# Normed causal attention, then three trees of leaf MLPs merged by attention

A Trainium2 kernel in raw Bass, and a series of changes to it. Each change is traced through the code, then its result is given.

Sixteen batches of 256 tokens pass through a software pipeline of 19 steps, in which every engine runs its own program and only semaphores order one engine against another. PE does projections, scores and transposes into PSUM, scalar and vector empty the banks, and vector also allocates, for each tree, a row of `xs_dram` to every token. Sync clears the pages of `xs_dram` by DMA, and gpsimd scatters the normalised rows, held in the ring `xn2s` and for the last batch in `vp[0]`, into them by indirect DMA. After the pipeline sync loads the pages four at a time, the leaf MLPs run on them, and their outputs in `ys_dram` are gathered back into token order for a last attention and the final sum.

## The inputs

The reference program's inputs, by name, type and shape:

~~~text
x: float32 [16, 256, 256]
ctx_1024: float32 [16, 256, 256]
L0_xattn_w_q: float32 [256, 256]
L0_xattn_w_k: float32 [256, 256]
L0_xattn_w_v: float32 [256, 256]
L0_xattn_w_o: float32 [256, 256]
L0_ffn_q_node_w: float32 [15, 256]
L0_ffn_q_node_b: float32 [15]
L0_ffn_q_w1: float32 [16, 256, 64]
L0_ffn_q_b1: float32 [16, 64]
L0_ffn_q_w2: float32 [16, 64, 256]
L0_ffn_q_b2: float32 [16, 256]
L0_ffn_k_node_w: float32 [15, 256]
L0_ffn_k_node_b: float32 [15]
L0_ffn_k_w1: float32 [16, 256, 64]
L0_ffn_k_b1: float32 [16, 64]
L0_ffn_k_w2: float32 [16, 64, 256]
L0_ffn_k_b2: float32 [16, 256]
L0_ffn_v_node_w: float32 [15, 256]
L0_ffn_v_node_b: float32 [15]
L0_ffn_v_w1: float32 [16, 256, 64]
L0_ffn_v_b1: float32 [16, 64]
L0_ffn_v_w2: float32 [16, 64, 256]
L0_ffn_v_b2: float32 [16, 256]
~~~

## The kernel

This version passes the check below. Parts that the changes do not touch are left out, as marked.

~~~python
from contextlib import ExitStack
import concourse.bass as bass
import numpy as np
from concourse import mybir
FP, BF, FR, I32 = mybir.dt.float32, mybir.dt.bfloat16, mybir.dt.float32r, mybir.dt.int32
ALU, ACT, AX = mybir.AluOpType, mybir.ActivationFunctionType, mybir.AxisListType
P = 128
NB, S, D = 16, 256, 256
T = S // P
C = D // P
NH = 16
DK = D // NH
HQ = 32 // DK
PARTS = 4
KS = PARTS * DK
TREES, LEAVES, NODES, HID = 3, 16, 15, 64
TL = TREES * LEAVES
RUN = P
NTOK = NB * S
BLOCKS = (NTOK - LEAVES) // RUN + LEAVES
BLOCKS += -BLOCKS % 8
ROWS = BLOCKS * RUN
EPS = 1e-5
WIDE = 3
Q_FACTOR = (2.0 ** 126, 2.0 ** 80, 2.0 ** 34), (2.0 ** -12, 2.0 ** -58, 2.0 ** -104)
K_FACTOR = (-2.0 ** -103, -2.0 ** -57, -2.0 ** -11), (-2.0 ** 35, -2.0 ** 81, -2.0 ** 127)
KN = KS + (P + WIDE - 1) // WIDE
KM = KN + 2
SC = DK ** -0.5
SC2 = D ** -0.5
PAIRS = NH // 2
STACKS = 4
QP, KP = 3, 2
UNLOADS = 16 * (QP + KP)
LAG = 3
RING = 3
SLOTS = 0, 1, 2, 4, 5, 6
NAL = 25
PIECES = 4
FIRST = 8
U = 4
UP = 8
KB = 13
XB = 8
QB = XB // 2
AHEAD = 2
TABLE2 = 3, 7
PAIRB = BLOCKS // 2
QUADB = BLOCKS // 4
W2, B1 = C * HID, C * HID + D
WROW = B1 + 1
def build(nc, x, ctxT, wqT, wkT, wvT, woT, nodeT, nodeb, leafw1, leafw2, out):
    ctx = ExitStack()
    scope = ExitStack()
    with ctx:
        def sb(name, shape, dt=FP, at=ctx):
            return at.enter_context(nc.sbuf_tensor(name, shape, dt))
        def sem(name):
            return ctx.enter_context(nc.semaphore(name))
        def sems(name, n=2):
            return [sem(f"{name}{i}") for i in range(n)]
        xs_dram = [nc.dram_tensor(f"xs_dram{t}", [ROWS, D], FP, kind="Internal").ap() for t in range(TREES)]
        parts_dram = [nc.dram_tensor(f"parts_dram{i}", [2, C, QP, P, S], FP, kind="Internal").ap() for i in range(2)]
        ys_dram = [nc.dram_tensor(f"ys_dram{t}", [ROWS, D], FP, kind="Internal").ap() for t in range(TREES)]
        x1_dram = nc.dram_tensor("x1_dram", [NTOK, D], FP, kind="Internal").ap()
# ... lines 66 to 89 left out
        pairs = [ctx.enter_context(nc.psum_tensor(f"banks{i}", [P, 2, 512], FP)) for i in range(4)]
        banks = [pairs[i // 2][:, i % 2, :] for i in range(8)]
        def at(name, shape, dt=FP):
            return sb(name, shape, dt, scope)
# ... lines 94 to 141 left out
        def carve(n, *shape):
            first = carved[0]
            carved[0] += n
            assert carved[0] <= 2 * LEAVES * WROW
            part = tables[:, first:first + n]
            return part.rearrange("p (t d) -> p t d", t=shape[0]) if shape else part
        vr = [carve(T * D, T) for _ in range(U)]
        qT, kT = ([carve(C * S) for _ in range(2)] for _ in "qk")
        pr = [carve(T * S, T) for _ in range(2)]
        prT = [carve(T * S, T) for _ in range(2)]
        m2, mb2, sum2, rsum2 = ([carve(T) for _ in range(2)] for _ in range(4))
        x1r = [carve(T * D, T) for _ in range(U)]
        res = [carve(T * D, T) for _ in range(U)]
        consts, weights, vp_ones = sem("consts"), sem("weights"), sem("vp_ones")
        ident_ok, ones_ok, wq_in, wk_in = (sem(n) for n in "ident_ok ones_ok wq_in wk_in".split())
        wt_late = sems("wt_late", TREES)
        x_in, c_in, xr_in = sems("x_in"), sems("c_in"), sems("xr_in")
        zeroed_first, zeroed, zeroed_last = sem("zeroed_first"), sems("zeroed"), sem("zeroed_last")
        (stats1, aggr1, var1, rstd1, xn_done, xnT_ps, xnT_sb, q_ps, qh_sb, ql_sb, k_ps, kh_sb, kl_sb,
         v_ps, v_sb, s_ps, max_sb, mT_ps, mh_sb, ml_sb, st_ps, exp_sb, pv_ps, nd_sb, ndT_ps, rden_sb, a_sb, aT_ps, aT_sb,
         wo_ps, x1_sb, stats2, aggr2, var2, rstd2, xn2_sb, xn2T_ps, xn2T_sb, node_ps, sc_sb,
         g_step, lvl2, lvl3, oh_sb, rank_ps, alloc, alloc_const) = (
            sem(n) for n in
            ("stats1 aggr1 var1 rstd1 xn_done xnT_ps xnT_sb q_ps qh_sb ql_sb k_ps kh_sb kl_sb "
             "v_ps v_sb s_ps max_sb mT_ps mh_sb ml_sb st_ps exp_sb pv_ps nd_sb ndT_ps rden_sb a_sb aT_ps aT_sb "
             "wo_ps x1_sb stats2 aggr2 var2 rstd2 xn2_sb xn2T_ps xn2T_sb node_ps sc_sb "
             "g_step lvl2 lvl3 oh_sb rank_ps alloc alloc_const").split())
        stacked = [sems(f"stacked_r{r}_") for r in range(4)]
        unloaded = sems("unloaded")
        passed = sem("passed")
        m_row, k_factor, q_factor = sem("m_row"), sem("k_factor"), sem("q_factor")
# ... lines 173 to 188 left out
        def ge(eng, semaphore, value):
            if not isinstance(value, int) or value > 0:
                eng.wait_ge(semaphore, value)
        def apart(eng):
            eng.sem_inc(passed)
        def pipeline(step):
            for b in range(NB + 3):
                step(b, b // 2, b % 2)
        def zero_from(b):
            return 3 * (b + 2) if b <= 4 else 18 + 2 * (b - 4)
        def by_page(ap):
            return ap.rearrange("(s g) d -> s g d", g=BLOCKS)
        def al(m, k):
            return NAL * m + k
        def scattered(eng, tree, m):
            eng.wait_ge(scat[tree][m % RING], 16 * T * (m // RING + 1))
        def xn2_rows(m):
            if m < NB - 1:
                return xn2s[m % RING]
            return vp[0][:].rearrange("p t h c -> p (t h c)")[:, 0:T * D].rearrange("p (t d) -> p t d", t=T)
        def lag(b):
            return LAG + 1 if b < NB - 1 else LAG
        def st_banks(b, p):
            return S_BANKS if PAIRS * b + p >= PAIRS * (NB - 2) + 5 and p % 2 == 1 else ST_BANKS
        def has(b, k):
            return 0 <= b + k < NB
        def upto(b, k):
            return min(b + k + 1, NB)
        def ge_edge(eng, semaphore, b, k):
            ge(eng, semaphore, upto(b, k))
        NCONST = 3
        WARM, FILL, FILL_K, FILL_X = 36, 6, 24, 8
        IDLE = 14, 24, 30, 8, 16, 70, 90
        NALC = 11
        S_BANKS, ST_BANKS, W_BANKS, G6, G7 = pairs[0], pairs[1], banks[4:6], banks[6], banks[7]
        block = ctx.enter_context(nc.Block())
        @block.sync
        def _(sp):
            def load_x(b, s):
                ge(sp, xn_done, T * (b - 1))
                sp.dma_start(xt[s][:], x[bass.ds(b * S, S), :].rearrange("(t p) d -> p t d", p=P)).then_inc(x_in[s], 16)
            def load_c(b, s):
                ge(sp, v_ps, b - 1)
                sp.dma_start(ct[s][:], ctxT[bass.ds(b * D, D), :].rearrange("(c p) k -> p c k", p=P)).then_inc(c_in[s], 16)
            def load_xr(b, s):
                ge(sp, x1_sb, b - 1)
                sp.dma_start(xr[s][:], x[bass.ds(b * S, S), :].rearrange("(t p) d -> p t d", p=P)).then_inc(xr_in[s], 16)
            def landed(n):
                return 16 * STACKS * n
            def unload(b, n, s, m):
                hi, lo, hi_sem, lo_sem = ((q_hi, q_lo, qh_sb, ql_sb), (k_hi, k_lo, kh_sb, kl_sb))[m]
                if m == 0:
                    for r in range(4):
                        ge(sp, stacked[r][s], landed(n))
                sp.wait_ge(hi_sem, b + 1)
                sp.wait_ge(lo_sem, b + 1)
                for r, part in enumerate((hi, lo, hi) if m == 0 else (hi, lo)):
                    sp.dma_start(parts_dram[s][m, :, r].rearrange("c p k -> p c k"), part[s][:].bitcast(FP)).then_inc(unloaded[s], 16)
            def stack(b, s, r, ms=(0, 1)):
                ge(sp, st_ps, PAIRS * (b - 2) + 2 * r + 2)
                c, par = r // HQ, r % HQ
                hs = slice(4 * r, 4 * r + 4)
                for m, full in enumerate((q4, k4)):
                    src = parts_dram[s][m, c].rearrange("r (d e n) k -> e (r d) (n k)", e=HQ, n=4)[par]
                    if m in ms:
                        for x in range(2):
                            first = x * DK if m == 0 else 0
                            sp.dma_start(full[s][2 * DK * x:2 * DK * (x + 1), hs, :].bitcast(FP).rearrange("p h k -> p (h k)"),
                                         src[first:first + 2 * DK, :]).then_inc(stacked[r][s], 16)
            def zero_pages(b):
                k = 3 if b <= 3 else 2
                done = zeroed_first if b <= 3 else zeroed_last if b >= NB else zeroed[b % 2]
                for tree in range(TREES):
                    sp.dma_start(by_page(xs_dram[tree])[:, zero_from(b):zero_from(b + 1), :],
                                 zero[:, 0:k * D].rearrange("p (r d) -> p r d", d=D)).then_inc(done, 16)
            def load_table(t, k):
                ls = slice(k * LEAVES // PIECES, (k + 1) * LEAVES // PIECES)
                sp.dma_start(wl[t][:, ls, 0:W2], leafw1[t, :, ls, :]).then_inc(wt_late[t], 16)
                for half in (0, HID):
                    sp.dma_start(wl[t][half:half + HID, ls, W2:WROW], leafw2[t, 0:HID, ls, :]).then_inc(wt_late[t], 16)
            def first_weights(k):
                ls = slice(k * LEAVES // FIRST, (k + 1) * LEAVES // FIRST)
                sp.dma_start(wl0[:, ls, 0:W2], leafw1[0, :, ls, :]).then_inc(wt_late[0], 16)
                for half in (0, HID):
                    sp.dma_start(wl0[half:half + HID, ls, W2:WROW], leafw2[0, 0:HID, ls, :]).then_inc(wt_late[0], 16)
# ... lines 274 to 278 left out
            def step(b, n, u):
                if b == NB - 1:
                    sp.wait_ge(ml_sb, b + 1)
                    sp.wait_ge(st_ps, PAIRS * (b - 1))
                    sp.dma_start(q4[u][KN + 1:KM, :, :].bitcast(FP), m_lo[0:NH, :].bitcast(FP)).then_inc(m_row, 16)
                if has(b, 3):
                    load_x(b + 3, 1 - u)
                if has(b, 1):
                    stack(b + 1, 1 - u, 2)
                if has(b, 1):
                    stack(b + 1, 1 - u, 3)
                if has(b, 2):
                    unload(b + 2, n + 1, u, 0)
                if b < NB:
                    zero_pages(b)
                if b == NB - 1:
                    for late in (NB, NB + 1, NB + 2):
                        zero_pages(late)
                if has(b, -1):
                    load_xr(b - 1, 1 - u)
                if has(b, -2):
                    ge(sp, x1_sb, b - 1)
                    sp.dma_start(x1_dram[bass.ds((b - 2) * S, S), :].rearrange("(t p) d -> p t d", p=P),
                                 x1[u][:]).then_inc(x1_out[u], 16)
                if has(b, 2):
                    sp.wait_ge(unloaded[u], UNLOADS * (n + 1) + 16 * QP)
                    unload(b + 2, n + 1, u, 1)
                    stack(b + 2, u, 0, ms=(0,))
                    sp.wait_ge(unloaded[u], UNLOADS * (n + 2))
                    stack(b + 2, u, 0, ms=(1,))
                if has(b, 3):
                    load_c(b + 3, 1 - u)
                if has(b, 2):
                    stack(b + 2, u, 1)
                if 0 <= b - 4 < FIRST:
                    first_weights(b - 4)
                if b >= NB - 1:
                    sp.wait_ge(xn_done, T * NB)
                    sp.wait_ge(v_ps, NB)
                    if b <= NB + 1:
                        sp.wait_ge(st_ps, PAIRS * (NB - 1))
                        for k in range(2):
                            load_table(1 if b <= NB else 2, (b - NB + 1) % 2 * 2 + k)
            def ramp():
                for b in range(2):
                    load_x(b, b)
                    load_c(b, b)
                unload(0, 0, 0, 1)
                load_x(2, 0)
                sp.wait_ge(unloaded[0], 16 * KP)
                for r in range(4):
                    stack(0, 0, r, ms=(1,))
                unload(0, 0, 0, 0)
                sp.wait_ge(unloaded[0], UNLOADS)
                for r in range(2):
                    stack(0, 0, r, ms=(0,))
                unload(1, 0, 1, 1)
                for r in range(2, 4):
                    stack(0, 0, r, ms=(0,))
                sp.wait_ge(unloaded[1], 16 * KP)
                unload(1, 0, 1, 0)
                for r in range(2):
                    stack(1, 1, r, ms=(1,))
                load_c(2, 0)
                sp.wait_ge(unloaded[1], UNLOADS)
                for r in range(2):
                    stack(1, 1, r, ms=(0,))
                sp.wait_ge(consts, NCONST)
                for b in (-2, -1):
                    zero_pages(b)
            ramp()
            pipeline(step)
            for s in range(2):
                sp.wait_ge(x1_out[s], 16 * (NB // 2))
            def quad_rows(ap, q):
                return by_page(ap)[:, 4 * q:4 * q + 4, :]
            def load_quad(q):
                if q % QUADB == 0:
                    for m in range(NB - RING, NB):
                        scattered(sp, q // QUADB, m)
                ge(sp, xbT_ps, q - QB + 1)
                rows = quad_rows(xs_dram[q // QUADB], q % QUADB)
                if q == 0:
                    sp.dma_start(xb[0][:, 0:2, :], rows[:, 0:2, :]).then_inc(xb_first, 16)
                    sp.dma_start(xb[0][:, 2:4, :], rows[:, 2:4, :]).then_inc(xb_in[0], 16)
                else:
                    sp.dma_start(xb[q % QB][:], rows).then_inc(xb_in[q % QB], 16)
            def store_quad(q):
                sp.wait_ge(y_sb, q + 1)
                sp.dma_start(quad_rows(ys_dram[q // QUADB], q % QUADB), yb[q % QB][:]).then_inc(y_out[q % QB], 16)
            sp.wait_ge(zeroed[0], 16 * TREES * 6)
            sp.wait_ge(zeroed[1], 16 * TREES * 6)
            sp.wait_ge(zeroed_last, 16 * TREES * 3)
            for q in range(QB + AHEAD):
                load_quad(q)
            for q in range(TREES * QUADB):
                if q + QB + AHEAD < TREES * QUADB:
                    load_quad(q + QB + AHEAD)
                store_quad(q)
                if q in TABLE2:
                    load_table(2, 2 + TABLE2.index(q))
            def rows(ap, b):
                return ap[bass.ds(b * S, S), :].rearrange("(t p) d -> p t d", p=P)
            def load_x1r(i, u):
                b = i * U + u
                ge(sp, res_sb, T * (b - U + 1))
                sp.dma_start(x1r[u][:], rows(x1_dram, b)).then_inc(x1r_in[u], 16)
            def store_final(i, u):
                b = i * U + u
                sp.wait_ge(res_sb, T * (b + 1))
                sp.dma_start(rows(out, b), res[u][:]).then_inc(r_out[u], 16)
            sp.wait_ge(y_sb, TREES * QUADB)
            for u in range(U):
                load_x1r(0, u)
# ... lines 393 to 401 left out
        def _(pe):
# ... lines 403 to 431 left out
            def weigh(b, u, r):
                c, par = r // HQ, r % HQ
                pe.wait_ge(exp_sb, PAIRS * b + 2 * r + 2)
                if r == 0:
                    pe.wait_ge(v_sb, b + 1)
                if r < HQ:
                    ge(pe, *((a_sb, HQ * (b - 1) + 1) if par == 0 else (aT_sb, b)))
                for kt in range(T):
                    for g in range(4):
                        t = 4 * r + g
                        last = mm(W_BANKS[par][32 * g:32 * g + 32, c * S + kt * P:c * S + S],
                                  vp[u][:, kt, t, :],
                                  pt[:, t, 0:S] if kt == 0 else pt[:, t, S:S + P],
                                  start=(kt == 0), stop=(kt == 1))
                last.then_inc(pv_ps, 1)
            def rows_of(b, par):
                pe.wait_ge(nd_sb, HQ * (b - 1) + par + 1)
# ... lines 449 to 463 left out
            def maxima_T(b, u):
                pe.wait_ge(max_sb, PAIRS * (b + 1))
                ge(pe, xnT_sb, upto(b, 2))
                ge_edge(pe, sc_sb, b, -3)
# ... lines 468 to 470 left out
            def warm(n):
                for _ in range(n):
                    mm(S_BANKS[:, 0, 0:P], onesb[:], onesb[:], start=True, stop=True)
            def step(b, n, u):
                for j in range(PAIRS):
# ... lines 476 to 511 left out
                        rows_of(b, 0)
                    if j == 4 and has(b, -2):
                        pe.wait_ge(xn2_sb, T * (b - 1))
                        if has(b, -3):
                            pe.wait_ge(alloc, al(b - 3, 3))
                        ge_edge(pe, ml_sb, b, 0)
                        for t in range(T):
                            for c in range(C):
                                last = nc.tensor.transpose(G6[:, c * S + t * P:c * S + t * P + P],
                                                           xn2_rows(b - 2)[:, t, c * P:c * P + P], ident[:])
                        last.then_inc(xn2T_ps, 1)
                        if b == NB + 1:
                            warm(IDLE[3])
                    if j == 5 and has(b, -1):
                        rows_of(b, 1)
                        if b == NB:
                            warm(IDLE[0])
                    if j == 5 and has(b, 1):
                        pe.wait_ge(c_in[1 - u], 16 * (n + 1 + u))
# ... lines 531 to 598 left out
            def ramp():
                pe.wait_ge(ones_ok, 1)
                warm(WARM)
                pe.wait_ge(c_in[0], 16)
                pe.wait_ge(wk_in, 16)
                project(W_BANKS[0], wk, lambda c: ct[0][:, c, :]).then_inc(k_ps, 1)
                warm(FILL_K)
                pe.wait_ge(ident_ok, 3)
                transpose_in(0)
                warm(FILL_X)
                pe.wait_ge(xnT_sb, 1)
                pe.wait_ge(wq_in, 16)
                project(G7, wq, lambda c: xnT[:, c * S:c * S + S]).then_inc(q_ps, 1)
                pe.wait_ge(c_in[1], 16)
                project(W_BANKS[1], wk, lambda c: ct[1][:, c, :]).then_inc(k_ps, 1)
                transpose_in(1)
                warm(FILL)
                pe.wait_ge(xnT_sb, 2)
                pe.wait_ge(qh_sb, 1)
                pe.wait_ge(ql_sb, 1)
                project(G7, wq, lambda c: xnT[:, c * S:c * S + S]).then_inc(q_ps, 1)
                warm(FILL)
                pe.wait_ge(weights, 16 * 5)
                pe.wait_ge(qh_sb, 2)
                pe.wait_ge(ql_sb, 2)
                for t in range(T):
                    for c in range(C):
                        last = mm(G7[:, t * D:t * D + D], ct[0][:, c, t * P:t * P + P], wv[:, c, :],
                                  start=(c == 0), stop=(c == C - 1))
                last.then_inc(v_ps, 1)
                for j in range(PAIRS):
                    first_scores(j)
                    if j == 5:
                        transpose_in(2)
# ... lines 633 to 640 left out
            Q = TREES * QUADB
            def block_T(q):
# ... lines 643 to 645 left out
                else:
                    pe.wait_ge(xb_in[w], 16 * (q // QB + 1))
                ge(pe, xbT_sb, q)
                for m in range(4):
                    if q == 0 and m == 2:
                        pe.wait_ge(xb_in[0], 16)
                    for c in range(C):
                        last = nc.tensor.transpose(banks[c][:, m * P:m * P + P], xb[w][:, m, c * P:c * P + P], ident[:])
                last.then_inc(xbT_ps, 1)
            def block_h(q):
                pe.wait_ge(xbT_sb, q + 1)
                pe.wait_ge(w_cp, 8 * (q + 1))
                ge(pe, h_sb, 2 * (q - 1))
                for r in range(2):
                    for c in range(C):
                        for e in range(2):
                            last = mm(banks[2 + q % 2][e * HID:(e + 1) * HID, r * P:r * P + P],
                                      wb1[(2 * q + r) % UP][:, e, c * HID:c * HID + HID], xbT[q % 2][:, c, 2 * e + r, :],
                                      start=(c == 0), stop=(c == C - 1))
                last.then_inc(h_ps, 1)
            def block_out(q):
                pe.wait_ge(h_sb, 2 * (q + 1))
# ... lines 668 to 671 left out
                for r in range(2):
# ... lines 673 to 676 left out
                    for e in range(2):
                        half, page = slice(e * HID, (e + 1) * HID), 4 * q + 2 * e + r
                        last = mm(pairs[2 + q % 2][:, e, r * D:r * D + D], sel[half, page:page + 1].to_broadcast([HID, P]),
                                  b2t[half, q // QUADB, :], start=False, stop=True)
                last.then_inc(y_ps, 1)
            block_T(0)
            block_T(1)
# ... lines 684 to 691 left out
            def transposes(i, u):
# ... lines 693 to 698 left out
                for ps, src, done, free in ((banks[0], q_all, tq_ps, qT_sb), (banks[1], k_all, tk_ps, kT_sb)):
                    ge(pe, free, b)
                    for t in range(T):
                        for c in range(C):
                            last = nc.tensor.transpose(ps[:, c * S + t * P:c * S + t * P + P],
                                                       src[:, b, t * D + c * P:t * D + c * P + P], ident[:])
                    last.then_inc(done, 1)
            def scores(i, u):
                b, w = i * U + u, u % 2
# ... lines 708 to 750 left out
        def _(act):
            def exps(b, p):
                act.wait_ge(st_ps, PAIRS * b + p + 1)
                if p % 2 == 0:
                    ge(act, pv_ps, 4 * (b - 1) + p // 2 + 1)
                nc.scalar.activation(pt[:, 2 * p:2 * p + 2, :], st_banks(b, p)[:, :, 0:S + P], ACT.Exp,
                                     scale=SC).then_inc(exp_sb, 1)
            def weighed(b, par):
                act.wait_ge(pv_ps, 4 * (b - 1) + 3 + par)
                ge(act, ndT_ps, HQ * (b - 2) + par + 1)
                nc.scalar.copy(nd[par][:], W_BANKS[par][:]).then_inc(nd_sb, 1)
# ... lines 762 to 810 left out
            for t in range(T):
                act.dma_start(ndb[:, t, :], nodeb.to_broadcast([P, TREES * NODES])).then_inc(weights, 16)
            def high(part, ps, ready, count, done):
                act.wait_ge(ready, count)
                nc.scalar.copy(part[:].rearrange("p c k -> p (c k)"), ps[:]).then_inc(done, 1)
            def ramp():
                act.wait_ge(k_factor, 8)
                nc.scalar.copy(k4[0][KS:P, :, :], kf.unsqueeze(1).to_broadcast([P - KS, NH, S])
                               ).then_inc(k_rows[0], 1)
                high(k_hi[0], W_BANKS[0], k_ps, 1, kh_sb)
                act.wait_ge(xnT_ps, 1)
                nc.scalar.copy(xnT[:], G6[:]).then_inc(xnT_sb, 1)
                high(q_hi[0], G7, q_ps, 1, qh_sb)
                high(k_hi[1], W_BANKS[1], k_ps, 2, kh_sb)
                act.wait_ge(xnT_ps, 2)
                nc.scalar.copy(xnT[:], G6[:]).then_inc(xnT_sb, 1)
                high(q_hi[1], G7, q_ps, 2, qh_sb)
                act.wait_ge(vp_ones, 2)
                act.wait_ge(v_ps, 1)
                nc.scalar.copy(vp[0][:].rearrange("p t h c -> p (t h) c")[:, :, 0:DK],
                               G7[:].rearrange("p (m c) -> p m c", c=DK)).then_inc(v_sb, 1)
            ramp()
            pipeline(step)
            def copy_xT(q):
                act.wait_ge(xbT_ps, q + 1)
                ge(act, h_ps, q - 1)
                nc.scalar.copy(xbT[q % 2][:].rearrange("p c m k -> p c (m k)"), pairs[0][:]).then_inc(xbT_sb, 1)
            def relu(q):
                act.wait_ge(h_ps, q + 1)
                ge(act, y_ps, q - 1)
                for r in range(2):
                    nc.scalar.activation(hT[q % 2][:, r, :], banks[2 + q % 2][:, r * P:r * P + P], ACT.Relu,
                                         bias=wb2[(2 * q + r) % UP][:, D:D + 1]).then_inc(h_sb, 1)
            def copy_y(q):
                act.wait_ge(y_ps, q + 1)
                ge(act, y_out[q % QB], 16 * (q // QB))
                nc.scalar.copy(yb[q % QB][:].rearrange("p (e r) d -> p e (r d)", e=2), pairs[2 + q % 2][:]).then_inc(y_sb, 1)
            Q = TREES * QUADB
            copy_xT(0)
# ... lines 850 to 884 left out
        def _(v):
# ... lines 886 to 900 left out
            def divide(b, par):
                v.wait_ge(ndT_ps, HQ * (b - 1) + par + 1)
                heads = W_BANKS[par][:].rearrange("p (m c) -> p m c", c=32)
                nc.vector.reciprocal(rden[par][:], heads[:, :, DK]).then_inc(rden_sb, 1)
                v.wait_ge(rden_sb, HQ * (b - 1) + par + 1)
                ge(v, aT_ps, b - 1)
                nc.vector.tensor_tensor(arow[:].rearrange("p t (c e g k) -> p (t c) e g k", c=C, e=HQ, g=4)[:, :, par],
                                        heads.rearrange("p (x g) c -> p x g c", g=4)[:, :, :, 0:DK],
                                        rden[par][:].rearrange("p (x g) -> p x g", g=4).unsqueeze(3).to_broadcast(
                                            [P, T * C, 4, DK]),
                                        ALU.mult).then_inc(a_sb, 1)
# ... lines 912 to 929 left out
            def residual_stats(b, u):
                v.wait_ge(x1_sb, b - 1)
                for t in range(T):
                    nc.vector.bn_stats(st2[:, t, :], x1[u][:, t, :]).then_inc(stats2, 1)
                v.wait_ge(stats2, T * (b - 1))
                ge(v, rstd2, b - 2)
                apart(v)
                for t in range(T):
                    nc.vector.bn_aggr(mv2[:, t, :], st2[:, t, :]).then_inc(aggr2, 1)
            def step(b, n, u):
                for j in range(PAIRS):
# ... lines 941 to 949 left out
                    if has(b, 1):
                        v.wait_ge(s_ps, PAIRS * (b + 1) + j + 1)
                        if j == 0:
                            ge(v, mT_ps, b)
# ... lines 954 to 960 left out
                        max_rows(b)
                    if j == 0 and b >= NB:
                        for part in (3, 4):
                            allocate(b - 3, part)
                    if j == 2 and has(b, 2):
                        low_part(b, u, q_hi, q_lo, qh_sb, ql_sb)
                    if j == 2 and has(b, -2):
                        v.wait_ge(rstd2, b - 1)
                        ge(v, xn2T_ps, b - 3)
                        if b - 2 == NB - 1:
                            v.wait_ge(pv_ps, 4 * (NB - 1))
                        elif b - 2 >= RING:
                            for r in range(TREES):
                                scattered(v, r, b - 2 - RING)
                        for t in range(T):
                            nc.vector.tensor_scalar(xn2_rows(b - 2)[:, t, :], x1[u][:, t, :], mv2[:, t, 0:1],
                                                    rs2[:, t:t + 1], ALU.subtract, ALU.mult).then_inc(xn2_sb, 1)
                    if j == 5 and has(b, -1):
                        divide(b, 1)
                    if j == 5 and has(b, 3):
                        norm_out(b + 3, 1 - u)
                    if j == 3 and has(b, -3) and b < NB:
                        allocate(b - 3, 3)
                    if j == 3 and has(b, 3):
                        norm_in(b + 3, n + 1 + u, 1 - u)
# ... lines 986 to 998 left out
            def output_bias(t):
                if t == 0:
                    v.wait_ge(b2_in, 16 * 4)
                    v.wait_ge(v_ps, NB)
                    nc.vector.tensor_scalar(pmod_i[:], pgno_i[:], 5, None, ALU.logical_shift_right).then_inc(pmod_sb, 1)
                    v.wait_ge(pmod_sb, 1)
                    nc.vector.scalar_tensor_tensor(pmod[:], pmod_i[:], -32.0, pgno[:], ALU.mult, ALU.add).then_inc(pmod_sb, 1)
# ... lines 1006 to 1012 left out
            def tree(b, n, u):
# ... lines 1014 to 1017 left out
                scr = sc[:].rearrange("p t (r m) -> p (t r) m", m=NODES)
                nc.vector.tensor_scalar(g2[:, :, :, 1], scr, 0.0, None, ALU.is_ge).then_inc(g_step, 1)
                nc.vector.tensor_scalar(g2[:, :, :, 0], scr, 0.0, None, ALU.is_lt).then_inc(g_step, 1)
                v.wait_ge(g_step, 2 * (b - 1))
                R = T * TREES
                src = g2[:, :, 0, :]
                for lvl, (dst, done) in enumerate(((l2[:], lvl2), (l3[:], lvl3),
# ... lines 1025 to 1030 left out
                    nc.vector.tensor_tensor(dst.rearrange("p r (m e) -> p r m e", e=2),
                                            src.unsqueeze(3).to_broadcast([P, R, m, 2]),
                                            g2[:, :, m - 1:2 * m - 1, :], ALU.mult).then_inc(done, 1)
                    if done is not oh_sb:
                        v.wait_ge(done, b - 1)
                    src = dst
            def allocate(m, j):
                s = m % 2
                tt, ts, stt = nc.vector.tensor_tensor, nc.vector.tensor_scalar, nc.vector.scalar_tensor_tensor
                def by_half(tile):
                    return tile[:].unsqueeze(1).to_broadcast([P, T, TL])
# ... lines 1042 to 1050 left out
                if j == 4:
                    v.wait_ge(alloc, al(m, 2))
                    ts(pages[1 - s][:], cnt_i[:], RUN.bit_length() - 1, None, ALU.logical_shift_right).then_inc(alloc, 1)
                    stt(over[:], rk[:], 1.0 / RUN, by_half(pages[s]), ALU.mult, ALU.is_ge).then_inc(alloc, 1)
                    v.wait_ge(alloc, al(m, 4))
# ... lines 1056 to 1069 left out
                if j == 6:
# ... lines 1071 to 1078 left out
                    stt(row[:], base[:], float(RUN), rk[:], ALU.mult, ALU.add).then_inc(alloc, 1)
                    ts(inside0[:], first[:], pgno[:, 0:1], None, ALU.is_le).then_inc(alloc, 1)
                    v.wait_ge(alloc, al(m, 16))
                    tt(own[:].rearrange("p t m -> p (t m)"), row[:].rearrange("p t m -> p (t m)"), oh[s][:],
# ... lines 1083 to 1092 left out
                    nc.vector.tensor_copy(place_i[:], placef[:]).then_inc(alloc, 1)
                    ts(place48[:], placef[:], float(BLOCKS), None, ALU.mult).then_inc(alloc, 1)
                    v.wait_ge(alloc, al(m, 22))
                    ts(page_i[:], place_i[:], RUN.bit_length() - 1, None, ALU.logical_shift_right).then_inc(alloc, 1)
                    v.wait_ge(alloc, al(m, 24))
                    stt(place[:, m * T * TREES:(m + 1) * T * TREES], page_i[:], float(1 - RUN * BLOCKS), place48[:],
# ... lines 1099 to 1110 left out
            def ramp():
                norm_in(0, 0, 0)
                low(k_hi[0], k_lo[0], W_BANKS[0], kh_sb, 1, kl_sb)
                norm_out(0, 0)
                norm_in(1, 0, 1)
                norm_out(1, 1)
                low(q_hi[0], q_lo[0], G7, qh_sb, 1, ql_sb)
                low(k_hi[1], k_lo[1], W_BANKS[1], kh_sb, 2, kl_sb)
                norm_in(2, 1, 0)
                low(q_hi[1], q_lo[1], G7, qh_sb, 2, ql_sb)
                v.wait_ge(q_factor, 7)
                nc.vector.tensor_copy(q4[0][KS:P, :, :], qf.unsqueeze(1).to_broadcast([P - KS, NH, S])
                                      ).then_inc(q_rows[0], 1)
                for j in range(PAIRS):
                    first_maxima(j)
                    if j == 1:
                        norm_out(2, 0)
# ... lines 1128 to 1141 left out
            v.wait_ge(pmod_sb, 2)
            nc.vector.tensor_scalar(sel[:], G7[:, 0:TREES * BLOCKS], pmod[:, 0:1], None, ALU.is_equal).then_inc(sel_sb2, 1)
            v.wait_ge(leaves, 1)
            def take_weights(tree, i, u):
                q, r = u // 2, u % 2
                if u == 0:
# ... lines 1148 to 1157 left out
            K = PAIRB // XB
            for tree in range(TREES):
                v.wait_ge(wt_late[tree], 48 * (FIRST if tree == 0 else PIECES))
                for u in range(XB):
                    take_weights(tree, tree * K, u)
# ... lines 1163 to 1170 left out
            def maxima(i, u):
# ... lines 1172 to 1176 left out
                ge(v, e2_sb, T * (b - 1))
                nc.vector.tensor_scalar(mb2[w][:], m2[w][:], SC2, None, ALU.mult).then_inc(mb2_sb, 1)
            def copy_pT(i, u):
                b, w = i * U + u, u % 2
# ... lines 1181 to 1210 left out
        def _(gp):
            pool = nc.gpsimd
            pool.memset(ident[:], 0.0).then_inc(ident_ok, 1)
            pool.memset(onesb[:], 1.0).then_inc(ones_ok, 1)
            pool.memset(mhalf[:], -0.5).then_inc(ident_ok, 1)
# ... lines 1216 to 1219 left out
            def half(ap, h):
                return ap[:, h * P:h * P + P]
# ... lines 1222 to 1237 left out
            def factors_q():
                pool.memset(qw, 0.0).then_inc(q_factor, 1)
                for i in range(WIDE):
                    gp.wait_ge(q_factor, 1 + 2 * i)
                    for h in range(T):
                        pool.affine_select(out=half(qw, h), in_=half(qw, h), compare_op=ALU.not_equal, fill=Q_FACTOR[h][i],
                                           base=WIDE * KS - i, pattern=[[1, P]], channel_multiplier=-WIDE
                                           ).then_inc(q_factor, 1)
            factors_k()
            def late_consts():
                for tile, value in ((cnt[0], 0.0), (pages[0], 0), (ends[0], 0.0), (shift[0], 0.0), (owner, 0.0), (smask, 1.0)):
                    pool.memset(tile[:], value).then_inc(alloc_const, 1)
                pool.iota(pgno_i[:], pattern=[[0, 1]], base=0, channel_multiplier=1).then_inc(alloc_const, 1)
                pool.iota(lidx_i[:], pattern=[[0, TREES], [1, LEAVES]], base=0, channel_multiplier=0).then_inc(alloc_const, 1)
                gp.wait_ge(alloc_const, 8)
                pool.memset(smask[:].rearrange("p (r l) -> p r l", l=LEAVES)[:, :, 0:1], 0.0).then_inc(alloc_const, 1)
                pool.tensor_copy(pgno[:], pgno_i[:]).then_inc(alloc_const, 1)
                pool.tensor_copy(lidx[:], lidx_i[:]).then_inc(alloc_const, 1)
                gp.wait_ge(alloc_const, 11)
                pool.memset(b2raw[:], 0.0).then_inc(b2_zero, 1)
                gp.wait_ge(b2_zero, 1)
            def rsqrt(b, aggr, mv, ve, var_sem, rs, rstd_sem, prev_read):
                gp.wait_ge(aggr, T * (b + 1))
                ge(gp, *prev_read)
                apart(gp)
                pool.tensor_scalar(ve[:], mv[:, :, 1], EPS, None, ALU.add).then_inc(var_sem, 1)
                gp.wait_ge(var_sem, b + 1)
                pool.tensor_tensor(rs[:], ve[:], mhalf[:], ALU.pow).then_inc(rstd_sem, 1)
            def scatter(m, tree, ts=range(T)):
                if m == 0:
                    gp.wait_ge(zeroed_first, 16 * TREES * 6)
                elif m + 3 >= NB:
                    gp.wait_ge(zeroed_last, 16 * TREES * 3)
                else:
                    gp.wait_ge(zeroed[(m + 3) % 2], 16 * TREES * ((m + 1) // 2))
                gp.wait_ge(alloc, al(m, NAL))
                for t in ts:
                    k = (m * T + t) * TREES + tree
                    gp.indirect_dma_start(xs_dram[tree], bass.IndirectOffsetOnAxis(ap=place[:, k:k + 1], axis=0),
                                          xn2_rows(m)[:, t, :], None).then_inc(scat[tree][m % RING], 16)
            def step(b, n, u):
                for j in range(PAIRS):
                    if j in SLOTS and has(b, -4) and b < NB - 1:
                        gp.wait_ge(exp_sb, PAIRS * (b - 1) + j + (LAG + 2 if j < LAG else LAG + 1))
                        scatter(b - 4, SLOTS.index(j) // T, (SLOTS.index(j) % T,))
                    if j in SLOTS and b == NB - 1:
                        gp.wait_ge(exp_sb, PAIRS * b - 1 + SLOTS.index(j))
                        scatter(b - 4, SLOTS.index(j) // T, (SLOTS.index(j) % T,))
                    if j == 1 and has(b, -2):
                        rsqrt(b - 2, aggr2, mv2, ve2, var2, rs2, rstd2, (xn2_sb, T * (b - 2)))
                    if j == 2 and b >= NB:
                        scatter(b - 3, 0)
                    if j == 4 and has(b, 3):
                        rsqrt(b + 3, aggr1, mv1, ve1, var1, rs1, rstd1, (xn_done, T * (b + 3)))
                    if j == 7 and b == NB - 1:
                        scatter(b - 3, 0)
            def ramp():
                rsqrt(0, aggr1, mv1, ve1, var1, rs1, rstd1, (xn_done, 0))
                factors_q()
                for s in range(2):
                    pool.memset(vp[s][:], 1.0).then_inc(vp_ones, 1)
                rsqrt(1, aggr1, mv1, ve1, var1, rs1, rstd1, (xn_done, T))
                pool.memset(trib[:], 1.0).then_inc(consts, 1)
                pool.memset(zero[:], 0.0).then_inc(consts, 1)
                gp.wait_ge(consts, 2)
                pool.affine_select(out=trib[:], in_=trib[:], compare_op=ALU.is_gt, fill=0.0, base=0,
                                   pattern=[[1, P]], channel_multiplier=-1).then_inc(consts, 1)
                rsqrt(2, aggr1, mv1, ve1, var1, rs1, rstd1, (xn_done, 2 * T))
                gp.wait_ge(consts, 3)
                gp.wait_ge(vp_ones, 2)
                gp.wait_ge(rstd1, 3)
                gp.wait_ge(q_factor, 7)
                gp.wait_ge(k_factor, 8)
                pool.tensor_copy(k4[1][KS:P, :, :], kf.unsqueeze(1).to_broadcast([P - KS, NH, S])
                                 ).then_inc(k_rows[1], 1)
                pool.tensor_copy(q4[1][KS:P, :, :], qf.unsqueeze(1).to_broadcast([P - KS, NH, S])
                                 ).then_inc(q_rows[1], 1)
                gp.wait_ge(k_rows[1], 1)
                gp.wait_ge(q_rows[1], 1)
                late_consts()
            ramp()
            pipeline(step)
            late = [(m, tree, t) for tree in range(1, TREES) for m in range(NB - RING - 1, NB) for t in range(T)]
            for n, (m, tree, t) in enumerate(late):
                q, third = 2 * n // 3, 2 * n % 3
                if third == 0:
                    gp.wait_ge(xbT_ps, q + 2)
                elif third == 1:
                    gp.wait_ge(h_ps, q + 1)
                else:
                    gp.wait_ge(y_ps, q + 1)
                scatter(m, tree, (t,))
            for tree in range(1, TREES):
                for m in range(NB - RING, NB):
                    scattered(gp, tree, m)
            for s in range(2):
                gp.wait_ge(x1_out[s], 16 * (NB // 2))
            def gather_row(tree, t, rows_all, done):
                m = t * TREES + tree
                gp.indirect_dma_start(rows_all[:, t // T, (t % T) * D:(t % T) * D + D], None, ys_dram[tree],
                                      bass.IndirectOffsetOnAxis(ap=place[:, m:m + 1], axis=0)).then_inc(done, 16)
            for tree, rows_all, done, count in ((0, q_all, q_in, NB * T), (1, k_all, k_in, KB * T)):
                for s in range(QB):
                    gp.wait_ge(y_out[s], 16 * (tree + 1) * QUADB // QB)
                for t in range(count):
                    gp.wait_ge(y_ps, (tree + 1) * QUADB + t * (QUADB - 2) // count)
                    gather_row(tree, t, rows_all, done)
            for s in range(QB):
                gp.wait_ge(y_out[s], 16 * TREES * QUADB // QB)
            def gather(i, u):
                b = i * U + u
# ... lines 1349 to 1363 left out
def kernel(**a):
# ... lines 1365 to 1374 left out
    def by_dim(w):
        return w.reshape(D, C, NH // C, DK).transpose(0, 1, 3, 2).reshape(D, D)
# ... lines 1377 to 1386 left out
    args = {k: nc.dram_tensor(k, v.shape, mybir.dt.from_np(v.dtype), kind="ExternalInput").ap()
            for k, v in arrays.items()}
    out = nc.dram_tensor("out", (NTOK, D), FP, kind="ExternalOutput").ap()
# ... lines 1390 to 1393 left out
~~~

## The check

Each version is built for the chip and then run in the instruction-level simulator with its race detector on. The run must end, and the outputs must be finite and agree with the reference within bounds. A version can fail by a data race (a PSUM bank conflict among them), a semaphore race, a deadlock, NaN or inf, wrong values, a read of memory that it has not written, or a refusal by the build. The simulator fills memory that was never written with NaN and refuses most reads of bytes that still belong to an earlier tile.

## Change 1, to the kernel above

~~~diff
--- before.py
+++ after.py
@@ -1280,17 +1280,21 @@
                     if j in SLOTS and has(b, -4) and b < NB - 1:
                         gp.wait_ge(exp_sb, PAIRS * (b - 1) + j + (LAG + 2 if j < LAG else LAG + 1))
                         scatter(b - 4, SLOTS.index(j) // T, (SLOTS.index(j) % T,))
-                    if j in SLOTS and b == NB - 1:
-                        gp.wait_ge(exp_sb, PAIRS * b - 1 + SLOTS.index(j))
-                        scatter(b - 4, SLOTS.index(j) // T, (SLOTS.index(j) % T,))
                     if j == 1 and has(b, -2):
                         rsqrt(b - 2, aggr2, mv2, ve2, var2, rs2, rstd2, (xn2_sb, T * (b - 2)))
                     if j == 2 and b >= NB:
-                        scatter(b - 3, 0)
+                        for m, tree in LAST_SCATTERS[b - NB]:
+                            scatter(m, tree)
                     if j == 4 and has(b, 3):
                         rsqrt(b + 3, aggr1, mv1, ve1, var1, rs1, rstd1, (xn_done, T * (b + 3)))
-                    if j == 7 and b == NB - 1:
-                        scatter(b - 3, 0)
+                    if j == 6 and b == NB - 1:
+                        for tree in range(TREES):
+                            scatter(b - 4, tree)
+                        for tree in range(TREES - 1):
+                            scatter(b - 3, tree)
+            LAST_SCATTERS = (((NB - 4, 2), (NB - 3, 0)),
+                             ((NB - 3, 1), (NB - 3, 2), (NB - 2, 0), (NB - 2, 1)),
+                             ((NB - 1, 0), (NB - 2, 2), (NB - 1, 1), (NB - 1, 2)))
             def ramp():
                 rsqrt(0, aggr1, mv1, ve1, var1, rs1, rstd1, (xn_done, 0))
                 factors_q()
@@ -1317,19 +1321,6 @@
                 late_consts()
             ramp()
             pipeline(step)
-            late = [(m, tree, t) for tree in range(1, TREES) for m in range(NB - RING - 1, NB) for t in range(T)]
-            for n, (m, tree, t) in enumerate(late):
-                q, third = 2 * n // 3, 2 * n % 3
-                if third == 0:
-                    gp.wait_ge(xbT_ps, q + 2)
-                elif third == 1:
-                    gp.wait_ge(h_ps, q + 1)
-                else:
-                    gp.wait_ge(y_ps, q + 1)
-                scatter(m, tree, (t,))
-            for tree in range(1, TREES):
-                for m in range(NB - RING, NB):
-                    scattered(gp, tree, m)
             for s in range(2):
                 gp.wait_ge(x1_out[s], 16 * (NB // 2))
             def gather_row(tree, t, rows_all, done):
~~~

The change moves the last batches' scatters from the `late` loop into gpsimd's final pipeline steps, listed in `LAST_SCATTERS`, and drops gpsimd's closing `scattered` waits. Two things are to be checked: whether every `scatter` wait on `alloc` and `zeroed_last` can be met without the `rsqrt` queued behind it, and whether the remaining `scattered` waits cover every later use of `xs_dram` and the scattered rows.

Gpsimd now issues batch 11 and trees 0 and 1 of batch 12 at `j == 6` of step 15, and the rest from `LAST_SCATTERS` at `j == 2` of steps 16 to 18: 15 pairs of batch and tree, each once. The highest `alloc` counts are 325, 350, 375 and 400 in steps 15 to 18. Vector allocates batch `b - 3` in its step `b`, where `v.wait_ge(rstd2, b - 1)` needs no call later than `rsqrt(b - 2)`, which gpsimd queues at `j == 1`, ahead of that step's scatters. `zeroed_last` receives 3 × 3 × 16 = 144 from sync's step 15, behind the attention counts `ml_sb` and `st_ps`. No scatter waits for an `rsqrt` behind it.

`load_quad` at `q` 0, 12 and 24 awaits 160, 160 and 192 for batches 13, 14 and 15 of its tree. Those are the full totals of the three ring semaphores, five, five and six batches of 32, so batches 11 and 12 are included. Vector rewrites `xn2s[2]` with batch 14 only after batch 11's 128; batch 14's own scatter needs `alloc` 375, raised a step later. Batch 15 goes to `vp[0]`. Gpsimd's printed gathers read `ys_dram`, which no scatter writes.

Verdict: it passes the check.

Result: the version passed the check.

## Change 2, on top of change 1

~~~diff
--- before.py
+++ after.py
@@ -202,10 +202,6 @@
             return NAL * m + k
         def scattered(eng, tree, m):
             eng.wait_ge(scat[tree][m % RING], 16 * T * (m // RING + 1))
-        def xn2_rows(m):
-            if m < NB - 1:
-                return xn2s[m % RING]
-            return vp[0][:].rearrange("p t h c -> p (t h c)")[:, 0:T * D].rearrange("p (t d) -> p t d", t=T)
         def lag(b):
             return LAG + 1 if b < NB - 1 else LAG
         def st_banks(b, p):
@@ -218,7 +214,7 @@
             ge(eng, semaphore, upto(b, k))
         NCONST = 3
         WARM, FILL, FILL_K, FILL_X = 36, 6, 24, 8
-        IDLE = 14, 24, 30, 8, 16, 70, 90
+        IDLE = 14, 24, 30, 8, 16, 70, 24
         NALC = 11
         S_BANKS, ST_BANKS, W_BANKS, G6, G7 = pairs[0], pairs[1], banks[4:6], banks[6], banks[7]
         block = ctx.enter_context(nc.Block())
@@ -257,10 +253,13 @@
                                          src[first:first + 2 * DK, :]).then_inc(stacked[r][s], 16)
             def zero_pages(b):
                 k = 3 if b <= 3 else 2
-                done = zeroed_first if b <= 3 else zeroed_last if b >= NB else zeroed[b % 2]
+                done = zeroed_first if b <= 3 else zeroed[b % 2]
                 for tree in range(TREES):
                     sp.dma_start(by_page(xs_dram[tree])[:, zero_from(b):zero_from(b + 1), :],
                                  zero[:, 0:k * D].rearrange("p (r d) -> p r d", d=D)).then_inc(done, 16)
+            def zero_after(b):
+                sp.wait_ge(zeroed[b % 2], 16 * TREES * ((b - 4) // 2))
+                zero_pages(b)
             def load_table(t, k):
                 ls = slice(k * LEAVES // PIECES, (k + 1) * LEAVES // PIECES)
                 sp.dma_start(wl[t][:, ls, 0:W2], leafw1[t, :, ls, :]).then_inc(wt_late[t], 16)
@@ -289,11 +288,10 @@
                     stack(b + 1, 1 - u, 3)
                 if has(b, 2):
                     unload(b + 2, n + 1, u, 0)
-                if b < NB:
+                if b <= NB:
                     zero_pages(b)
-                if b == NB - 1:
-                    for late in (NB, NB + 1, NB + 2):
-                        zero_pages(late)
+                if b == NB + 1:
+                    zero_after(b + 1)
                 if has(b, -1):
                     load_xr(b - 1, 1 - u)
                 if has(b, -2):
@@ -319,6 +317,8 @@
                         sp.wait_ge(st_ps, PAIRS * (NB - 1))
                         for k in range(2):
                             load_table(1 if b <= NB else 2, (b - NB + 1) % 2 * 2 + k)
+                    if b == NB:
+                        zero_after(b + 1)
             def ramp():
                 for b in range(2):
                     load_x(b, b)
@@ -353,9 +353,6 @@
             def quad_rows(ap, q):
                 return by_page(ap)[:, 4 * q:4 * q + 4, :]
             def load_quad(q):
-                if q % QUADB == 0:
-                    for m in range(NB - RING, NB):
-                        scattered(sp, q // QUADB, m)
                 ge(sp, xbT_ps, q - QB + 1)
                 rows = quad_rows(xs_dram[q // QUADB], q % QUADB)
                 if q == 0:
@@ -366,10 +363,16 @@
             def store_quad(q):
                 sp.wait_ge(y_sb, q + 1)
                 sp.dma_start(quad_rows(ys_dram[q // QUADB], q % QUADB), yb[q % QB][:]).then_inc(y_out[q % QB], 16)
-            sp.wait_ge(zeroed[0], 16 * TREES * 6)
-            sp.wait_ge(zeroed[1], 16 * TREES * 6)
-            sp.wait_ge(zeroed_last, 16 * TREES * 3)
-            for q in range(QB + AHEAD):
+            sp.wait_ge(zeroed[0], 16 * TREES * 8)
+            sp.wait_ge(zeroed[1], 16 * TREES * 7)
+            for m in range(NB - RING, NB):
+                scattered(sp, 0, m)
+            for q in range(QB):
+                load_quad(q)
+            for tree in range(1, TREES):
+                for m in range(NB - RING, NB):
+                    scattered(sp, tree, m)
+            for q in range(QB, QB + AHEAD):
                 load_quad(q)
             for q in range(TREES * QUADB):
                 if q + QB + AHEAD < TREES * QUADB:
@@ -518,7 +521,7 @@
                         for t in range(T):
                             for c in range(C):
                                 last = nc.tensor.transpose(G6[:, c * S + t * P:c * S + t * P + P],
-                                                           xn2_rows(b - 2)[:, t, c * P:c * P + P], ident[:])
+                                                           xn2s[(b - 2) % RING][:, t, c * P:c * P + P], ident[:])
                         last.then_inc(xn2T_ps, 1)
                         if b == NB + 1:
                             warm(IDLE[3])
@@ -967,13 +970,11 @@
                     if j == 2 and has(b, -2):
                         v.wait_ge(rstd2, b - 1)
                         ge(v, xn2T_ps, b - 3)
-                        if b - 2 == NB - 1:
-                            v.wait_ge(pv_ps, 4 * (NB - 1))
-                        elif b - 2 >= RING:
+                        if b - 2 >= RING:
                             for r in range(TREES):
                                 scattered(v, r, b - 2 - RING)
                         for t in range(T):
-                            nc.vector.tensor_scalar(xn2_rows(b - 2)[:, t, :], x1[u][:, t, :], mv2[:, t, 0:1],
+                            nc.vector.tensor_scalar(xn2s[(b - 2) % RING][:, t, :], x1[u][:, t, :], mv2[:, t, 0:1],
                                                     rs2[:, t:t + 1], ALU.subtract, ALU.mult).then_inc(xn2_sb, 1)
                     if j == 5 and has(b, -1):
                         divide(b, 1)
@@ -1266,15 +1267,13 @@
             def scatter(m, tree, ts=range(T)):
                 if m == 0:
                     gp.wait_ge(zeroed_first, 16 * TREES * 6)
-                elif m + 3 >= NB:
-                    gp.wait_ge(zeroed_last, 16 * TREES * 3)
                 else:
                     gp.wait_ge(zeroed[(m + 3) % 2], 16 * TREES * ((m + 1) // 2))
                 gp.wait_ge(alloc, al(m, NAL))
                 for t in ts:
                     k = (m * T + t) * TREES + tree
                     gp.indirect_dma_start(xs_dram[tree], bass.IndirectOffsetOnAxis(ap=place[:, k:k + 1], axis=0),
-                                          xn2_rows(m)[:, t, :], None).then_inc(scat[tree][m % RING], 16)
+                                          xn2s[m % RING][:, t, :], None).then_inc(scat[tree][m % RING], 16)
             def step(b, n, u):
                 for j in range(PAIRS):
                     if j in SLOTS and has(b, -4) and b < NB - 1:
~~~

The change keeps the last batch's rows in `xn2s`, counts the last zeroing on `zeroed` with `zero_after`, moves sync's `scattered` waits and shortens one `IDLE` entry. Two things are to be checked: whether every scatter of batch `NB - 4` has finished before its `xn2s` slot is rewritten, and whether each `zeroed` count that `scatter` awaits is reached and covers the pages it needs.

Batch 15's rows now go to `xn2s[0]`, batch 12's slot. Vector's step 17 first calls `scattered(v, r, 12)`: 160 on `scat[r][0]`, five batches of 32. Gpsimd issued batch 12 in steps 15 and 16. Batch 15's scatter, which shares that semaphore, needs `alloc` 400 from vector's step 18, so it cannot fill the 160. `ge(v, xn2T_ps, b - 3)` covers the transposes. Sync awaits the full totals of tree 0 before `load_quad(0)` and those of trees 1 and 2 before `load_quad(4)`, ahead of their first pages at `q` 12 and 24.

`zeroed[0]` gets 8 × 48 = 384 and `zeroed[1]` 7 × 48 = 336. Batches 13, 14 and 15 await 336, 336 and 384, met by calls 16, 17 and 18. Call `m + 3` ends at page 18 + 2m, enough for 256(m + 1) tokens over 16 leaves. `zero_after` awaits 288 before call 17 and 336 before call 18.

Call 16 follows sync's wait for `x1_sb` 14, the residual of batch 13, whose `xr` load sync issued behind `zero_pages(14)`. Both DMAs span 128 partitions, hence 16 engines. The DMA page of the Trainium skill states that an engine's semaphore write lands after all its earlier writes. So 288 on `zeroed[0]` means call 14 has landed.

Verdict: it passes the check.

Result: the version passed the check.

## Change 3, to the kernel above

~~~diff
--- before.py
+++ after.py
@@ -257,10 +257,13 @@
                                          src[first:first + 2 * DK, :]).then_inc(stacked[r][s], 16)
             def zero_pages(b):
                 k = 3 if b <= 3 else 2
-                done = zeroed_first if b <= 3 else zeroed_last if b >= NB else zeroed[b % 2]
+                done = zeroed_first if b <= 3 else zeroed[b % 2]
                 for tree in range(TREES):
                     sp.dma_start(by_page(xs_dram[tree])[:, zero_from(b):zero_from(b + 1), :],
                                  zero[:, 0:k * D].rearrange("p (r d) -> p r d", d=D)).then_inc(done, 16)
+            def zero_after(b):
+                sp.wait_ge(zeroed[b % 2], 16 * TREES * ((b - 4) // 2))
+                zero_pages(b)
             def load_table(t, k):
                 ls = slice(k * LEAVES // PIECES, (k + 1) * LEAVES // PIECES)
                 sp.dma_start(wl[t][:, ls, 0:W2], leafw1[t, :, ls, :]).then_inc(wt_late[t], 16)
~~~

The change makes `zero_pages` signal `zeroed[b % 2]` for all batches past the third, and defines a helper `zero_after`. Two things are to be checked: whether each wait on `zeroed_last`, in `scatter` and before `load_quad`, has increments that reach its count, and whether the counts awaited on `zeroed` still stand for landed pages once late zeroing shares those semaphores.

After the diff `done` is either `zeroed_first` or `zeroed[b % 2]`, so `zero_pages` no longer increments `zeroed_last`. `scatter` from batch 13 on, and sync before `load_quad`, still wait for 16 × 3 × 3 = 144 on it, which cannot be reached. The first of these waits is `scatter(13, 0)` in gpsimd's step 16, and step 15 already holds a fault.

In step 15 gpsimd's `scatter(11, ...)` waits for `zeroed[0]` at 48 × 6 = 288, meant as calls 4, 6, ... 14 of `zero_pages`. Sync's step 15 runs the `late` loop straight after `zero_pages(15)`, and call 16 adds to the same `zeroed[0]`. Sync waits neither for gpsimd to pass 288 nor for call 14 to land; `zero_after` is never called. On top of 240 from calls 4 to 12, two tree DMAs of call 14 plus one of call 16 also make 288.

The DMA page of the Trainium skill warns of this: with two DMAs in flight on one semaphore, the later one's increments fill the earlier one's count. A scatter may then write page 38 or 39 before its zeroing lands, so the semaphore race would lose rows on a chip too.

Verdict: it fails with a semaphore race.

Result: the version failed with a semaphore race.

~~~text
SemaphoreRace: SP (I-809) increments semaphore 117:zeroed0 from 288 to 304 and is not ordered after Pool (I-12221)'s wait for it >= 288, which can be met by SP (I-796) (incremented it to 256), SP (I-797) (incremented it to 272), SP (I-798) (incremented it to 288) and also by SP (I-797) (incremented it to 272), SP (I-798) (incremented it to 288) and this update: on hardware the wait may pass after either.
~~~
